# A change to a kernel

A Trainium2 kernel in raw Bass. Each change is traced through the code before it is run; then its result is given, and at the end why.

## The inputs

The reference program's inputs, by name, type and shape:

~~~text
L0_attn_x: float32 [2, 1024, 512]
L0_attn_Wqkv: float32 [512, 384]
L0_attn_bqkv: float32 [384]
L0_attn_Wo: float32 [128, 512]
L0_attn_bo: float32 [512]
L0_ffn_gate_qweight: int32 [64, 1376]
L0_ffn_gate_scales: float32 [4, 1376]
L0_ffn_gate_qzeros: int32 [4, 172]
L0_ffn_gate_g_idx: int32 [512]
L0_ffn_up_qweight: int32 [64, 1376]
L0_ffn_up_scales: float32 [4, 1376]
L0_ffn_up_qzeros: int32 [4, 172]
L0_ffn_up_g_idx: int32 [512]
L0_ffn_down_qweight: int32 [172, 512]
L0_ffn_down_scales: float32 [10, 512]
L0_ffn_down_qzeros: int32 [10, 64]
L0_ffn_down_g_idx: int32 [1376]
~~~

## The kernel

This version passes the check below. Parts that the changes do not touch are left out, as marked.

~~~python
from contextlib import ExitStack
import numpy as np
import concourse.bass as bass
from concourse import mybir
F32 = mybir.dt.float32
F32R = mybir.dt.float32r
BF16 = mybir.dt.bfloat16
I32 = mybir.dt.int32
ALU = mybir.AluOpType
ACT = mybir.ActivationFunctionType
AX_X = mybir.AxisListType.X
P = 128
TOKENS, HID, INTER = 2048, 512, 1376
PACK, BITS, GROUP = 8, 4, 128
ROWS = 512
ROUNDS = TOKENS // ROWS
RT = ROWS // P
KT = HID // P
NT = -(-INTER // P)
GK, GD = HID // GROUP, INTER // GROUP
HEAD = HID // 4
SEQ = 1024
QT = SEQ // P
EPS = 1e-5
SCALE = float(np.float32(1.0) / np.sqrt(np.float32(HEAD)))
PASSES = ((0, 0), (0, 1), (1, 0))
UNITS = 3 * NT
QSLOTS = 6
ITEM_QKV = UNITS
ITEM_O = UNITS + KT
ITEM_FFN = (0, UNITS + KT + 1)
Z_ROW = 32
FOLD = 64
D_TILES = 6
D_COLS = D_TILES * P
D_FROM = INTER - D_COLS
def width(i):
    return min(P, INTER - i * P)
def macaron(nc, x, w_qkv, b_qkv, w_o, b_o, packed, scales, zeros, g_idx, ident, shifts, groups, out):
    ctx = ExitStack()
    with ctx:
        at = [-(-nc.sbuf_base // 64) * 64]
        def place(name, shape, dtype, offset=None):
            size = int(np.prod(shape[1:])) * (2 if dtype == BF16 else 4)
            t = nc.alloc_sbuf_tensor_at(name, shape, dtype, offset=at[0] if offset is None else offset)
            if offset is None:
                at[0] += -(-size // 32) * 32
            return t
# ... lines 49 to 51 left out
        wd = place("wd", [P, NT, 2, HID], F32R)
        xT = place("xT", [P, 2, KT, ROWS], F32R)
        xn = place("xn", [P, RT, HID], F32)
        xres = place("xres", [P, RT, HID], F32)
        hs = place("hs", [P, 2, ROWS], F32)
        hT = place("hT", [P, 2, 2, ROWS], F32R)
        qs_at = at[0]
        qs = place("qs", [P, QSLOTS, KT, P], I32)
# ... lines 60 to 79 left out
        def scratch(name, shape, dtype):
            t = place(name, shape, dtype, free[0])
            free[0] += -(-int(np.prod(shape[1:])) * (2 if dtype == BF16 else 4) // 32) * 32
            return t
        SC = GK * INTER // P
        ZP = 16
        ZC = GK * INTER // PACK // ZP
        SP_D, SC_D = 8 * GD, HID // 8
        ZP_D, ZC_D = 4 * GD, HID // PACK // 4
# ... lines 89 to 101 left out
        def place_over(name, shape, dtype):
            t = place(name, shape, dtype, over[0])
            over[0] += int(np.prod(shape[1:])) * 4
            return t
# ... lines 106 to 109 left out
        kT = place_over("kT", [P, 2, SEQ], F32R)
        vt = place_over("vt", [P, ROWS], F32)
        v = place_over("v", [P, 2, QT, HEAD], F32R)
        pr = place_over("pr", [P, 2, SEQ], F32)
        pT = place_over("pT", [P, 2, 2, QT, 2 * P], F32R)
        oT = place_over("oT", [P, 2, 2, 2 * P], F32R)
        xT_odd = place_over("xT_odd", [P, 2, KT, ROWS], F32R)
        osb = place_over("osb", [P, 2, HID], F32)
        mx = place_over("mx", [P, QT], F32)
# ... lines 119 to 122 left out
        def x_rows(t):
            return xn_odd if isinstance(t, int) and t in (5, 7) else xn
        def x_turned(t):
            return xT_odd if isinstance(t, int) and t in (5, 7) else xT
        XN_LOADS = {6: 5, 7: 2, 8: 6}
        ps = ctx.enter_context(nc.psum_tensor("ps", [P, 8, 512], F32))
        TURN_BANK = (2, 3, 0, 1)
        Z_BANK, S_BANK, DOWN_BANK = 2, 3, 4
        def turn_bank(t, k):
            return 4 + k if isinstance(t, int) and t == 0 else TURN_BANK[k]
        PT_BANK, PV_BANK, OUT_BANK, VT_BANK = 2, 0, 1, 3
        V_BANK, Q_BANK, K_BANK = 4, 5, 6
        stream = nc.dram_tensor("stream", [2 * TOKENS, HID], F32, kind="Internal").ap()
        def sem(name):
            return ctx.enter_context(nc.semaphore(name))
# ... lines 138 to 148 left out
        s_silu, s_hhi, s_xhi, s_whi, s_qkvhi, s_exp, s_phi, s_ohi, s_out = (
            sem(n) for n in ("s_silu", "s_hhi", "s_xhi", "s_whi", "s_qkvhi", "s_exp", "s_phi", "s_ohi", "s_out"))
        s_h, s_hlo, s_xlo, s_sum, s_bn, s_var, s_ln, s_int, s_unp, s_wf, s_tab, s_oh = (
            sem(n) for n in ("s_h", "s_hlo", "s_xlo", "s_sum", "s_bn", "s_var", "s_ln", "s_int", "s_unp", "s_wf", "s_tab", "s_oh"))
        s_qkvlo, s_max, s_nmx, s_plo, s_olo, s_rinv, s_last = (
            sem(n) for n in ("s_qkvlo", "s_max", "s_nmx", "s_plo", "s_olo", "s_rinv", "s_last"))
        s_cst, s_cut, s_ohd, s_rstd, s_wlo, s_xb, s_att = (
            sem(n) for n in ("s_cst", "s_cut", "s_ohd", "s_rstd", "s_wlo", "s_xb", "s_att"))
        def by_dve(b, j):
            return b == 1 and j >= QT - 2
        def out_bank(b, j):
            return DOWN_BANK + j % 2 if by_dve(b, j) else OUT_BANK
        def f32(ap):
            return ap.bitcast(F32)
        def unit(u):
            return u % 3, u // 3
        def unit_view(u, flat):
            m, i = unit(u)
            if m == 2:
                return flat[0:width(i), :]
            return flat.rearrange("p (k c) -> p k c", k=KT)[:, :, 0:width(i)]
        def unit_weights(u, half):
            m, i = unit(u)
            if m == 2:
                return wd[0:width(i), i, half, :]
            return wgu[:, i, half, m, :, 0:width(i)]
        q_count = [0] * QSLOTS
        q_ready = {}
        for n in range(2 * UNITS):
            q_count[n % QSLOTS] += 16 * (1 if n % 3 == 2 else KT)
            q_ready[n] = q_count[n % QSLOTS]
        src_of = (x, stream[TOKENS:2 * TOKENS, :])
        dst_of = (stream[0:TOKENS, :], out)
        def row_tiles(dram, first):
            return dram[bass.ds(first, ROWS), :].rearrange("(r p) c -> p r c", p=P)
        def flat(ap, n_cols):
            return ap.rearrange("g n -> (g n)").rearrange("(p c) -> p c", c=n_cols)
        def table(eng, m, at_row=0):
            if m == 2:
                (_, _, _, parts, _, _, zb), dst, g, done = cuts[1], tab_d, GD, d_tab[3 if at_row else 2]
            else:
                (_, _, _, parts, _, _, zb), dst, g, done, at_row = cuts[0], tab_gu, GK, d_tab[m], FOLD * m
                parts, zb = parts[:, :, m * SC:(m + 1) * SC], zb[m * ZP:(m + 1) * ZP, :, :]
            for j in range(3):
                eng.dma_start(dst[at_row + j * g:at_row + (j + 1) * g, :], parts[:, j, :]).then_inc(done, 16)
            row = at_row + Z_ROW
            eng.dma_start(dst[row:row + g, :], zb.rearrange("p c j -> p (c j)")).then_inc(done, 16)
        def maker(eng, semaphore):
            made = [0]
            def step(*instructions):
                for make in instructions:
                    make().then_inc(semaphore, 1)
                    made[0] += 1
                eng.wait_ge(semaphore, made[0])
            return step
        CUT_STEPS, ZERO_STEPS = 5, PACK + 1
        def cut_scales(eng, step, sc, rest, rest2, parts, zq, zi, zb):
            step(lambda: eng.tensor_copy(parts[:, 0, :], sc))
            step(lambda: eng.tensor_tensor(out=rest, in0=sc, in1=parts[:, 0, :], op=ALU.subtract))
            step(lambda: eng.tensor_copy(parts[:, 1, :], rest))
            step(lambda: eng.tensor_tensor(out=rest2, in0=rest, in1=parts[:, 1, :], op=ALU.subtract))
            step(lambda: eng.tensor_copy(parts[:, 2, :], rest2))
        def unpack_zeros(eng, step, sc, rest, rest2, parts, zq, zi, zb):
            step(*(lambda j=j: eng.tensor_scalar(zi[:, :, j], zq, BITS * j, 15, ALU.logical_shift_right, ALU.bitwise_and)
                   for j in range(PACK)))
            step(lambda: eng.tensor_scalar(zb.rearrange("p c j -> p (c j)"), zi.rearrange("p c j -> p (c j)"),
                                           1.0, None, ALU.add))
        def clamp_and_compare(eng, step, cols, n_groups, which, dst):
            step(lambda: eng.tensor_scalar(idf[:, cols], idx[:, cols], -float(n_groups), n_groups - 1.0, ALU.max, ALU.min))
            step(lambda: eng.tensor_scalar(dst, idf[:, cols], grp[:, which + 2:which + 3], None, ALU.is_equal))
        def one_hot(eng, step, cols, which, dst):
            step(lambda: eng.scalar_tensor_tensor(out=dst, in0=idf[:, cols], scalar=grp[:, which:which + 1], in1=dst,
                                                  op0=ALU.is_equal, op1=ALU.add))
        GU_COLS, DOWN_COLS = slice(0, HID), slice(HID, HID + D_COLS)
        block = ctx.enter_context(nc.Block())
        @block.sync
        def _(sp):
            def load_round(dram, first, t):
                odd = x_rows(t) is xn_odd
                sp.wait_ge(s_turn, KT * (t - (1 if odd or t in (6, 8) else 0)) if isinstance(t, int) else KT * t)
                sp.dma_start(x_rows(t)[:, :, :], row_tiles(dram, first)).then_inc(d_xn_odd if odd else d_xn, 16)
            def load_residual(dram, first, t, slots=range(RT)):
                for r in slots:
                    row = first + r * P
                    sp.wait_ge(d_st[r], 16 * t)
                    sp.dma_start(xres[:, r, :], dram[bass.ds(row, P), :]).then_inc(d_res[r], 16)
            def load_units(phase, units):
                for u in units:
                    n = UNITS * phase + u
                    m, i = unit(u)
                    s = n % QSLOTS
                    if u >= QSLOTS:
                        sp.wait_ge(s_int, n - QSLOTS + 1)
                    kt = range(1) if m == 2 else range(KT)
                    for k in kt:
                        if m == 2:
                            rows = packed[2][i * 16:i * 16 + width(i) // PACK, :]
                            dst = unit_view(u, qs[:, s, :, :].rearrange("p k c -> p (k c)"))
                        else:
                            rows = packed[m][k * 16:(k + 1) * 16, i * P:i * P + width(i)]
                            dst = qs[:, s, k, 0:width(i)]
                        n_rows, n_cols = rows.shape
                        src = rows.rearrange("r (o c) -> r o c", o=1).to_broadcast([n_rows, PACK, n_cols])
                        sp.dma_start(dst, src).then_inc(d_q[s], 16)
            def store_round(dram, first, f):
                for r in range(RT):
                    row = first + r * P
                    count = RT * f + r + 1
                    if not isinstance(count, int):
                        count = sp.to_reg(count)
                        sp.wait_ge(s_tab, 5)
                    sp.wait_ge(s_sum, count)
                    sp.dma_start(dram[bass.ds(row, P), :], xres[:, r, :]).then_inc(d_st[r], 16)
            (sc_gu, _, _, parts_gu, zq_gu, _, zb_gu), (sc_d, _, _, parts_d, zq_d, _, zb_d) = cuts
            for m in range(2):
                sp.dma_start(sc_gu[:, m * SC:(m + 1) * SC], flat(scales[m], SC)).then_inc(d_cut_gu, 16)
            for m in range(2):
                sp.dma_start(zq_gu[m * ZP:(m + 1) * ZP, :], flat(zeros[m], ZC)).then_inc(d_cut_gu, 16)
            sp.dma_start(sc_d, flat(scales[2], SC_D)).then_inc(d_cut_d, 16)
            sp.dma_start(zq_d, flat(zeros[2], ZC_D)).then_inc(d_cut_d, 16)
            sp.dma_start(grp[:, :], groups).then_inc(d_small, 16)
            sp.dma_start(shift[:, :], shifts).then_inc(d_small, 16)
            sp.dma_start(idt[:, :], ident).then_inc(d_small, 16)
            load_units(0, [0])
            sp.wait_ge(s_tab, CUT_STEPS + ZERO_STEPS)
            table(sp, 1)
            load_units(0, [1, 2])
            sp.wait_ge(s_cut, CUT_STEPS)
            sp.wait_ge(s_tab, CUT_STEPS + 2 * ZERO_STEPS)
            table(sp, 2)
            load_units(0, [3])
            table(sp, 2, FOLD)
            def ffn(phase):
                src, dst = (x, stream[TOKENS:2 * TOKENS, :])[phase], (stream[0:TOKENS, :], out)[phase]
                t0, f0 = 8 * phase, 4 * phase
                load_round(src, ROWS, t0 + 1)
                if phase == 0:
                    for r in range(RT):
                        sp.dma_start(xres[:, r, :], src[r * P:(r + 1) * P, :]).then_inc(d_res[r], 16)
                    load_units(0, range(4, UNITS))
                else:
                    load_residual(src, 0, t0)
                    load_units(1, range(QSLOTS, UNITS))
                store_round(dst, 0, f0)
                with sp.Fori(0, ROUNDS - 2) as before:
                    c = before + 1
                    load_round(src, ROWS * (c + 1), t0 + c + 1)
                    load_residual(src, ROWS * c, t0 + c)
                    store_round(dst, ROWS * c, f0 + c)
                c = ROUNDS - 1
                if phase == 0:
                    load_round(stream, 0, t0 + ROUNDS)
                load_residual(src, ROWS * c, t0 + c)
                if phase == 0:
                    for k in range(KT):
                        item = ITEM_QKV + k
                        sp.wait_ge(s_wlo, item - 1)
                        sp.dma_start(wf[:, item % 2, 0:3 * HEAD], w_qkv[k * P:(k + 1) * P, :]).then_inc(d_wf[item % 2], 16)
                    sp.wait_ge(s_up, NT * c + 4)
                    load_round(stream, ROWS, 5)
                    sp.wait_ge(s_up, NT * c + 6)
                    sp.wait_ge(s_wlo, ITEM_O - 1)
                    sp.dma_start(wf[:, ITEM_O % 2, :], w_o).then_inc(d_wo, 16)
                    sp.dma_start(bo[:, :], b_o.rearrange("(o n) -> o n", o=1).to_broadcast([P, HID])).then_inc(d_bo, 16)
                store_round(dst, ROWS * c, f0 + c)
            ffn(0)
            for b in range(2):
                t = 4 + 2 * b
                base = 2 * ROWS * b
                if b == 0:
                    load_round(stream, base + 2 * ROWS, t + 2)
                load_residual(stream, base, t)
                if b == 0:
                    load_round(stream, base + 3 * ROWS, t + 3)
                else:
                    sp.wait_ge(s_qkv, 3 * ROUNDS)
                    load_units(1, range(QSLOTS))
                def store(j):
                    if by_dve(b, j):
                        sp.wait_ge(s_last, j - QT + 3)
                    else:
                        sp.wait_ge(s_att, QT * b + j + 1)
                    row = TOKENS + base + j * P
                    sp.dma_start(stream[row:row + P, :], xres[:, j % RT, :]).then_inc(d_st[j % RT], 16)
                store(0)
                for j in range(1, RT):
                    store(j)
                    load_residual(stream, base + ROWS, t + 1, [j - 1])
                load_residual(stream, base + ROWS, t + 1, [RT - 1])
                if b == 0:
                    load_round(stream, TOKENS, t + 4)
                for j in range(RT, QT):
                    store(j)
            ffn(1)
            for r in range(RT):
                sp.wait_ge(d_st[r], 16 * 3 * ROUNDS)
        @block.tensor
        def _(pe):
            def product(bank_ap, lhs, rhs, first, last):
                for n, (a, b) in enumerate(PASSES):
                    mm = pe.matmul(bank_ap, lhs(a), rhs(b), start=first and n == 0, stop=last and n == 2)
                return mm
            def turn(t, kts):
                for k in kts:
                    for r in range(RT):
                        mm = pe.transpose(ps[:, turn_bank(t, k), r * P:(r + 1) * P], x_rows(t)[:, r, k * P:(k + 1) * P],
                                          idt[:, :])
                    mm.then_inc(s_turn, 1)
            def gate_up(i, m, pair, kts=range(KT), by_tile=False):
                w = width(i)
                for k in kts:
                    if by_tile:
                        pe.wait_ge(s_xlo, k + 1)
                    mm = product(ps[0:w, 2 * pair + m, :], lambda h: wgu[:, i, h, m, k, 0:w], lambda h: xT[:, h, k, :],
                                 k == 0, k == KT - 1)
                if k == KT - 1:
                    mm.then_inc((s_gate, s_up)[m], 1)
            def down(i, n):
                w = width(i)
                pe.wait_ge(s_hlo, n + 1)
                for r in range(RT):
                    mm = product(ps[:, DOWN_BANK + r, :], lambda h: hT[0:w, i % 2, h, r * P:(r + 1) * P],
                                 lambda h: wd[0:w, i, h, :], i == 0, i == NT - 1)
                mm.then_inc(s_down, 1)
            def scales_zeros(phase, u):
                if u >= UNITS:
                    return
                m, i = unit(u)
                w = width(i)
                if u:
                    if phase == 0 and u in (2, 3 * D_TILES + 2):
                        if u == 2:
                            pe.wait_ge(s_oh, 4)
                        pe.wait_ge(d_tab[2 if u == 2 else 3], 64)
                    pe.wait_ge(s_wf, UNITS * phase + u)
                g = (GK, GK, GD)[m]
                row = FOLD if m == 1 or (m == 2 and i >= D_TILES) else 0
                for rows, bank in ((slice(row + Z_ROW, row + Z_ROW + g), Z_BANK), (slice(row, row + 3 * g), S_BANK)):
                    if m == 2:
                        col = i * P - (D_FROM if row else 0)
                        mm = pe.matmul(ps[0:w, bank, :], oh_d[rows, col:col + w], tab_d[rows, :], start=True, stop=True)
                    else:
                        for k in range(KT):
                            mm = pe.matmul(ps[:, bank, k * P:k * P + w], oh_gu[rows, k * P:(k + 1) * P],
                                           tab_gu[rows, i * P:i * P + w], start=True, stop=True)
                mm.then_inc(s_sz, 1)
            def ffn_round(phase, c, dequant, turn_next):
                f, t, item = 4 * phase + c, 8 * phase + c, ITEM_FFN[phase]
                if dequant and phase == 0:
                    pe.wait_ge(d_tab[1], 64)
                    scales_zeros(phase, 1)
                else:
                    pe.wait_ge(s_xlo, KT * (t + 1))
                for i in range(NT):
                    n = NT * f + i
                    pair = 0 if dequant else i % 2
                    if dequant:
                        pe.wait_ge(s_wlo, item + 3 * i + 1)
                        if i:
                            pe.wait_ge(s_h, n)
                    elif i >= 2:
                        pe.wait_ge(s_h, n - 1)
                    if dequant and i == 0:
                        for m in range(2):
                            if m:
                                pe.wait_ge(s_wlo, item + 2)
                            for half in range(2):
                                gate_up(0, m, pair, (2 * half, 2 * half + 1), by_tile=phase == 0 and m == 0)
                                scales_zeros(phase, 2 + 2 * m + half)
                        continue
                    gate_up(i, 0, pair)
                    if dequant:
                        scales_zeros(phase, 3 * i + 3)
                        pe.wait_ge(s_wlo, item + 3 * i + 2)
                    gate_up(i, 1, pair)
                    if dequant:
                        scales_zeros(phase, 3 * i + 4)
                    if i == 0:
                        continue
                    if i == NT - 1:
                        break
                    if i == 1:
                        if not dequant:
                            pe.wait_ge(s_sum, RT * f)
                        elif phase:
                            pe.wait_ge(s_last, 2)
                    if dequant:
                        pe.wait_ge(s_wlo, item + 3 * (i - 1) + 3)
                    down(i - 1, n - 1)
                    if dequant:
                        scales_zeros(phase, 3 * i + 5)
                n = NT * f + NT - 1
                if turn_next:
                    pe.wait_ge(s_ln, RT * (t + 2))
                    if dequant:
                        pe.wait_ge(s_wf, UNITS * (phase + 1))
                    else:
                        pe.wait_ge(s_h, n)
                    turn(t + 1, (0, 1))
                if dequant:
                    pe.wait_ge(s_wlo, item + UNITS)
                down(NT - 2, n - 1)
                if turn_next:
                    pe.wait_ge(s_h, n + 1)
                    turn(t + 1, (2, 3))
                down(NT - 1, n)
            def qkv_product(a, j, bank):
                src = x_turned(4 + a)
                for k in range(KT):
                    if j == 2:
                        pe.wait_ge(s_xlo, KT * (4 + a) + k + 1)
                    mm = product(ps[:, bank, :], lambda h: wq[:, h, k, j * HEAD:(j + 1) * HEAD], lambda h: src[:, h, k, :],
                                 k == 0, k == KT - 1)
                mm.then_inc(s_qkv, 1)
            def qkv(a):
                t = 4 + a
                if a == 0:
                    pe.wait_ge(s_ln, RT * (t + 2))
                    pe.wait_ge(s_xlo, KT * (t + 1))
                    turn(t + 1, range(KT))
                    pe.wait_ge(s_sum, RT * ROUNDS - 3)
                    pe.wait_ge(s_wlo, ITEM_O)
                if a % 2:
                    pe.wait_ge(s_qkvhi, 4 * (a - 1) + 1)
                if a != 2:
                    qkv_product(a, 2, V_BANK)
                if a:
                    pe.wait_ge(s_ln, RT * (t + 2))
                    turn(t + 1, (0, 1))
                else:
                    pe.wait_ge(s_sum, RT * ROUNDS)
                if a % 2:
                    pe.wait_ge(s_qkvlo, 3 * (a - 1) + 1)
                qkv_product(a, 0, Q_BANK)
                if a % 2:
                    pe.wait_ge(s_qkvlo, 3 * (a - 1) + 2)
                qkv_product(a, 1, K_BANK)
                if a:
                    turn(t + 1, (2, 3))
                pe.wait_ge(s_qkvhi, 4 * a + 1)
                pe.wait_ge(s_xlo, KT * (t + 1) + 2)
                for r in range(RT):
                    mm = pe.transpose(ps[:, VT_BANK, r * P:(r + 1) * P], vt[:, r * P:(r + 1) * P], idt[:, :])
                mm.then_inc(s_vturn, 1)
            def score(b, j):
                m = QT * b + j
                if j >= 2:
                    pe.wait_ge(s_exp, m - 1)
                for half in range(2):
                    mm = product(ps[:, 4 + 2 * (j % 2) + half, :], lambda h: qT[:, h, j * P:(j + 1) * P],
                                 lambda h: kT[:, h, half * 512:(half + 1) * 512], True, True)
                mm.then_inc(s_score, 1)
            def turn_p(b, j):
                m = QT * b + j
                pe.wait_ge(s_exp, m + 1)
                for half in range(2):
                    if j:
                        pe.wait_ge(s_plo, 2 * m + half - 1)
                    for k in range(4):
                        c = half * 4 + k
                        mm = pe.transpose(ps[:, PT_BANK + half, k * P:(k + 1) * P], pr[:, j % 2, c * P:(c + 1) * P], idt[:, :])
                    mm.then_inc(s_pturn, 1)
            def pv(b, g):
                pe.wait_ge(s_plo, 2 * QT * b + 4 * g + 4)
                if g:
                    pe.wait_ge(s_olo, 4 * b + g)
                for c in range(QT):
                    mm = product(ps[:, PV_BANK, 0:2 * P], lambda h: v[:, h, c, :], lambda h: pT[:, g % 2, h, c, :],
                                 c == 0, c == QT - 1)
                mm.then_inc(s_pv, 1)
            def project(b, j):
                g = j // 2
                pe.wait_ge(s_olo, 4 * b + g + 1)
                if j and not by_dve(b, j):
                    pe.wait_ge(s_out, QT * b + j)
                product(ps[:, out_bank(b, j), :], lambda h: oT[:, g % 2, h, (j % 2) * P:(j % 2 + 1) * P],
                        lambda h: wo[:, h, :], True, True).then_inc(s_proj, 1)
            pe.wait_ge(d_tab[0], 64)
            pe.wait_ge(s_oh, 3)
            scales_zeros(0, 0)
            pe.wait_ge(d_small, 48)
            pe.wait_ge(s_ln, RT)
            turn(0, range(KT))
            ffn_round(0, 0, True, True)
            with pe.Fori(1, ROUNDS) as c:
                ffn_round(0, c, False, True)
            for b in range(2):
                qkv(2 * b)
                qkv(2 * b + 1)
                pe.wait_ge(s_qkvlo, 3 * (2 * b + 1) + 2)
                score(b, 0)
                score(b, 1)
                pe.wait_ge(s_qkvlo, 3 * (2 * b + 2))
                pe.wait_ge(s_xlo, KT * (7 + 2 * b))
                for g in range(QT // 2):
                    turn_p(b, 2 * g)
                    if g < 3:
                        score(b, 2 * g + 2)
                    if g:
                        if g == 1:
                            pe.wait_ge(s_wlo, ITEM_O + 1)
                        project(b, 2 * g - 2)
                    turn_p(b, 2 * g + 1)
                    if g < 3:
                        score(b, 2 * g + 3)
                    if g:
                        project(b, 2 * g - 1)
                    if b and g == 3:
                        pe.wait_ge(s_plo, 4 * QT)
                        scales_zeros(1, 0)
                    pv(b, g)
                if b:
                    scales_zeros(1, 1)
                else:
                    pe.wait_ge(s_exp, QT)
                    qkv_product(2, 2, V_BANK)
                project(b, QT - 2)
                project(b, QT - 1)
                if b == 0:
                    pe.wait_ge(s_out, QT)
            pe.wait_ge(s_out, 2 * QT - 2)
            ffn_round(1, 0, True, True)
            with pe.Fori(1, ROUNDS - 1) as c:
                ffn_round(1, c, False, True)
            ffn_round(1, ROUNDS - 1, False, False)
        @block.scalar
        def _(act):
            def x_hi(t, kts=range(KT)):
                for k in kts:
                    act.wait_ge(s_turn, KT * t + k + 1)
                    act.activation(x_turned(t)[:, 0, k, :], ps[:, turn_bank(t, k), :], ACT.Copy).then_inc(s_xhi, 1)
            def w_hi(phase, u):
                if u >= UNITS:
                    return
                item = ITEM_FFN[phase] + u
                act.wait_ge(s_wf, UNITS * phase + u + 1)
                act.activation(unit_weights(u, 0), unit_view(u, wf[:, item % 2, :]), ACT.Copy).then_inc(s_whi, 1)
            def ffn_round(phase, c, dequant, turn_next, last_of_first=False):
                f, t = 4 * phase + c, 8 * phase + c
                if dequant and phase == 0:
                    w_hi(phase, 0)
                    w_hi(phase, 1)
                for i in range(NT):
# ... lines 592 to 605 left out
                    if dequant:
                        w_hi(phase, 3 * i + 4)
                        w_hi(phase, 3 * i + 5)
                    if last_of_first and 1 <= i <= KT:
                        slot = (ITEM_QKV + i - 1) % 2
                        act.wait_ge(d_wf[slot], 16 * ((i + 1) // 2))
# ... lines 612 to 633 left out
            def p_hi(b, j):
                m, g = QT * b + j, j // 2
                for half in range(2):
                    act.wait_ge(s_pturn, 2 * m + half + 1)
                    if g >= 2 and j % 2 == 0 and half == 0:
                        act.wait_ge(s_pv, 4 * b + g - 1)
                    act.activation(pT[:, g % 2, 0, 4 * half:4 * half + 4, (j % 2) * P:(j % 2 + 1) * P],
                                   ps[:, PT_BANK + half, :].rearrange("p (k c) -> p k c", k=4), ACT.Copy).then_inc(s_phi, 1)
            def exp(b, j):
                m = QT * b + j
                act.wait_ge(s_nmx, m + 1)
                if j >= 2:
                    act.wait_ge(s_pturn, 2 * m - 2)
                act.activation(pr[:, j % 2, :], ps[:, 4 + 2 * (j % 2):6 + 2 * (j % 2), :].rearrange("p a c -> p (a c)"), ACT.Exp,
                               bias=nmx[:, j:j + 1], scale=SCALE, accum_out=sums[:, j:j + 1]).then_inc(s_exp, 1)
            def scaled(b, j):
                m = QT * b + j
                act.wait_ge(s_rinv, m + 1)
                act.wait_ge(s_proj, m + 1)
                if m >= 2:
                    act.wait_ge(s_att, m - 1)
                act.activation(osb[:, j % 2, :], ps[:, OUT_BANK, :], ACT.Copy, scale=rinv[:, j:j + 1]).then_inc(s_out, 1)
            def v_bias(a):
                act.wait_ge(s_qkv, 3 * a + 1)
                act.activation(vt[:, :], ps[:, V_BANK, :], ACT.Identity, bias=bqkv[:, 2:3]).then_inc(s_qkvhi, 1)
            for b in range(2):
                for half in range(2):
                    a = 2 * b + half
                    if a == 0:
                        x_hi(5)
# ... lines 664 to 667 left out
                    for j, (dst, bank) in enumerate(((qT, Q_BANK), (kT, K_BANK))):
                        act.wait_ge(s_qkv, 3 * a + j + 2)
                        act.activation(dst[:, 0, half * ROWS:(half + 1) * ROWS], ps[:, bank, :], ACT.Identity,
                                       bias=bqkv[:, j:j + 1]).then_inc(s_qkvhi, 1)
                    if a:
                        x_hi(5 + a, (2, 3))
                    act.wait_ge(s_vturn, a + 1)
                    act.activation(v[:, 0, 4 * half:4 * half + 4, :].rearrange("p c d -> p (c d)"), ps[:, VT_BANK, :], ACT.Copy)\
                        .then_inc(s_qkvhi, 1)
                exp(b, 0)
                exp(b, 1)
                for g in range(QT // 2):
# ... lines 680 to 687 left out
                    if g:
                        scaled(b, 2 * g - 1)
                    if b and g == 3:
                        w_hi(1, 0)
                    act.wait_ge(s_pv, 4 * b + g + 1)
# ... lines 693 to 707 left out
        def _(dve):
            def ln_stats(t, tiles, n_load=None):
                if n_load is not None:
                    dve.wait_ge(d_xn_odd if x_rows(t) is xn_odd else d_xn, 16 * n_load)
                for r in tiles:
                    if isinstance(t, int) and t == 0:
                        dve.wait_ge(d_x0[r], 16)
                    dve.bn_stats(stats[:, r, :], x_rows(t)[:, r, :]).then_inc(s_bn, 1)
            def ln_var(t):
                dve.wait_ge(s_bn, RT * (t + 1))
                dve.memset(spare[:, :], 0.0)
                for r in range(RT):
                    aggr = dve.bn_aggr(mv[:, r, :], stats[:, r, :])
                aggr.then_inc(s_var, 1)
                dve.wait_ge(s_var, 2 * t + 1)
                dve.tensor_scalar(rstd[:, :], mv[:, :, 1], EPS, None, ALU.add).then_inc(s_var, 1)
            def ln_apply(t, tiles):
                dve.wait_ge(s_rstd, t + 1)
                for r in tiles:
                    dve.tensor_scalar(x_rows(t)[:, r, :], x_rows(t)[:, r, :], mv[:, r, 0:1], rstd[:, r:r + 1],
                                      ALU.subtract, ALU.mult).then_inc(s_ln, 1)
            def x_lo(t, kts=range(KT)):
                dst = x_turned(t)
                for k in kts:
                    dve.wait_ge(s_xhi, KT * t + k + 1)
                    dve.tensor_tensor(out=dst[:, 1, k, :], in0=ps[:, turn_bank(t, k), :], in1=f32(dst[:, 0, k, :]),
                                      op=ALU.subtract).then_inc(s_xlo, 1)
            def unpack(phase, u):
                if u >= UNITS:
                    return
                n = UNITS * phase + u
                s = n % QSLOTS
                dve.wait_ge(d_q[s], q_ready[n])
                flat = unit_view(u, qs[:, s, :, :].rearrange("p k c -> p (k c)"))
                dve.tensor_scalar(flat, flat, shift[0:flat.shape[0], 0:1], 15, ALU.logical_shift_right,
                                  ALU.bitwise_and).then_inc(s_unp, 1)
# ... lines 744 to 758 left out
            def ffn_round(phase, c, dequant, turn_next, last_of_first=False):
                f, t = 4 * phase + c, 8 * phase + c
                if dequant and phase == 0:
                    dequantise(phase, 1)
                    dve.wait_ge(s_ohd, 2)
                    one_hot(dve, compare, DOWN_COLS, 1, oh_d[:, :])
                for i in range(NT):
                    n = NT * f + i
                    w = width(i)
                    pair = 0 if dequant else i % 2
                    if dequant:
                        for u in (2, 3, 4) if i == 0 else (3 * i + 3,):
                            dequantise(phase, u)
                    dve.wait_ge(s_up, n + 1)
                    dve.wait_ge(s_silu, n + 1)
                    dve.tensor_tensor(out=hs[0:w, i % 2, :], in0=hs[0:w, i % 2, :], in1=ps[0:w, 2 * pair + 1, :],
                                      op=ALU.mult).then_inc(s_h, 1)
                    if dequant and i:
                        dequantise(phase, 3 * i + 4)
                    if turn_next:
                        if i in (2, 3):
                            ln_stats(t + 1, (2 * i - 4, 2 * i - 3), (c + 1 if phase == 0 else c + 7) if i == 2 else None)
                        if i == 4:
                            ln_var(t + 1)
                        if i in (5, 6):
                            ln_apply(t + 1, (2 * i - 10, 2 * i - 9))
                    if last_of_first:
                        if i in (7, 8):
                            ln_stats(5, (2 * i - 14, 2 * i - 13), 1 if i == 7 else None)
                        if i == 9:
                            ln_var(5)
                        if i == 10:
                            ln_apply(5, range(RT))
                    dve.wait_ge(s_hhi, n + 1)
                    dve.tensor_tensor(out=hT[0:w, i % 2, 1, :], in0=hs[0:w, i % 2, :], in1=f32(hT[0:w, i % 2, 0, :]),
                                      op=ALU.subtract).then_inc(s_hlo, 1)
                    if dequant:
                        dequantise(phase, 3 * i + 5)
                if turn_next:
                    x_lo(t + 1)
                dve.wait_ge(s_down, NT * (f + 1))
                for r in range(RT):
                    dve.wait_ge(d_res[r], 16 * (t + 1))
                    dve.scalar_tensor_tensor(out=xres[:, r, :], in0=ps[:, DOWN_BANK + r, :], scalar=0.5, in1=xres[:, r, :],
                                             op0=ALU.mult, op1=ALU.add).then_inc(s_sum, 1)
            dve.wait_ge(d_cut_gu, 64)
            tables = maker(dve, s_tab)
            cut_scales(dve, tables, *cuts[0])
            unpack_zeros(dve, tables, *cuts[0])
            ln_stats(0, range(RT))
            ln_var(0)
            dve.wait_ge(d_small, 48)
            dve.wait_ge(d_idx_gu, 32)
            compare = maker(dve, s_oh)
            clamp_and_compare(dve, compare, GU_COLS, GK, 0, oh_gu[:, :])
            one_hot(dve, compare, GU_COLS, 0, oh_gu[:, :])
            dve.wait_ge(d_cut_d, 32)
            unpack_zeros(dve, tables, *cuts[1])
            ln_apply(0, range(RT))
            unpack(0, 0)
            dequantise(0, 0)
            x_lo(0)
            ffn_round(0, 0, True, True)
            with dve.Fori(1, ROUNDS - 1) as c:
                ffn_round(0, c, False, True)
            ffn_round(0, ROUNDS - 1, False, True, last_of_first=True)
            def maximum(b, j):
                m = QT * b + j
                dve.wait_ge(s_score, m + 1)
                dve.reduce_max(mx[:, j:j + 1], ps[:, 4 + 2 * (j % 2):6 + 2 * (j % 2), :].rearrange("p a c -> p (a c)"), AX_X)\
                    .then_inc(s_max, 1)
                dve.wait_ge(s_max, m + 1)
                dve.tensor_scalar(nmx[:, j:j + 1], mx[:, j:j + 1], -SCALE, None, ALU.mult).then_inc(s_nmx, 1)
            def p_lo(b, j):
                m, g = QT * b + j, j // 2
                for half in range(2):
                    dve.wait_ge(s_phi, 2 * m + half + 1)
                    at_ = (slice(4 * half, 4 * half + 4), slice((j % 2) * P, (j % 2 + 1) * P))
                    dve.tensor_tensor(out=pT[:, g % 2, 1, at_[0], at_[1]],
                                      in0=ps[:, PT_BANK + half, :].rearrange("p (k c) -> p k c", k=4),
                                      in1=f32(pT[:, g % 2, 0, at_[0], at_[1]]), op=ALU.subtract).then_inc(s_plo, 1)
            def inverse(b, j):
                dve.wait_ge(s_exp, QT * b + j + 1)
                dve.reciprocal(rinv[:, j:j + 1], sums[:, j:j + 1]).then_inc(s_rinv, 1)
            def total(b, j):
                m = QT * b + j
                dve.wait_ge(s_rinv, m + 1)
                dve.wait_ge(s_proj, m + 1)
                dve.wait_ge(s_xb, m + 1)
                dve.scalar_tensor_tensor(out=xres[:, j % RT, :], in0=ps[:, out_bank(b, j), :], scalar=rinv[:, j:j + 1],
                                         in1=xres[:, j % RT, :], op0=ALU.mult, op1=ALU.add).then_inc(s_last, 1)
            def qk_lo(a, j, dst, bank):
                dve.wait_ge(s_qkvhi, 4 * a + j + 2)
                cols = slice(a % 2 * ROWS, (a % 2 + 1) * ROWS)
                dve.scalar_tensor_tensor(out=dst[:, 1, cols], in0=ps[:, bank, :], scalar=bqkv[:, j:j + 1],
                                         in1=f32(dst[:, 0, cols]), op0=ALU.add, op1=ALU.subtract).then_inc(s_qkvlo, 1)
            for b in range(2):
                for half in range(2):
                    a = 2 * b + half
                    t = 6 + a if a < 3 else None
                    x_lo(5 + a, (0, 1) if a else range(KT))
                    qk_lo(a, 0, qT, Q_BANK)
                    if t:
                        ln_stats(t, range(RT), XN_LOADS[t])
                    qk_lo(a, 1, kT, K_BANK)
                    if a:
                        x_lo(5 + a, (2, 3))
                    dve.wait_ge(s_qkvhi, 4 * a + 4)
                    rows_ = slice(4 * half, 4 * half + 4)
                    dve.tensor_tensor(out=v[:, 1, rows_, :].rearrange("p c d -> p (c d)"), in0=ps[:, VT_BANK, :],
                                      in1=f32(v[:, 0, rows_, :]).rearrange("p c d -> p (c d)"), op=ALU.subtract)\
                        .then_inc(s_qkvlo, 1)
                    if t and half == 0:
                        ln_var(t)
                        ln_apply(t, range(RT))
                maximum(b, 0)
                maximum(b, 1)
                for g in range(QT // 2):
                    p_lo(b, 2 * g)
                    if g < 3:
                        maximum(b, 2 * g + 2)
                    p_lo(b, 2 * g + 1)
                    inverse(b, 2 * g)
                    inverse(b, 2 * g + 1)
                    if g < 3:
                        maximum(b, 2 * g + 3)
                    if t and g == 1:
                        ln_var(t)
                    if b and g == 3:
                        unpack(1, 0)
                        dequantise(1, 0)
                    dve.wait_ge(s_ohi, 4 * b + g + 1)
                    dve.tensor_tensor(out=oT[:, g % 2, 1, :], in0=ps[:, PV_BANK, 0:2 * P], in1=f32(oT[:, g % 2, 0, :]),
                                      op=ALU.subtract).then_inc(s_olo, 1)
                    if t and g == 2:
                        ln_apply(t, range(RT))
                if b:
                    dequantise(1, 1)
                    total(b, QT - 2)
                    total(b, QT - 1)
            ffn_round(1, 0, True, True)
            with dve.Fori(1, ROUNDS - 1) as c:
                ffn_round(1, c, False, True)
            ffn_round(1, ROUNDS - 1, False, False)
        @block.gpsimd
        def _(pool):
            def deviation(t):
                pool.wait_ge(s_var, 2 * (t + 1))
                pool.tensor_tensor(out=rstd[:, :], in0=rstd[:, :], in1=mhalf[:, :], op=ALU.pow).then_inc(s_rstd, 1)
            def w_lo(phase, u):
                if u >= UNITS:
                    return
                item = ITEM_FFN[phase] + u
                pool.wait_ge(s_whi, item + 1)
                pool.tensor_tensor(out=unit_weights(u, 1), in0=unit_view(u, wf[:, item % 2, :]),
                                   in1=f32(unit_weights(u, 0)), op=ALU.subtract).then_inc(s_wlo, 1)
            pool.memset(mhalf[:, :], -0.5).then_inc(s_cst, 1)
            pool.wait_ge(s_cst, 1)
            pool.wait_ge(d_cut_d, 32)
            cut_scales(pool, maker(pool, s_cut), *cuts[1])
            deviation(0)
            pool.wait_ge(d_small, 48)
            pool.wait_ge(d_idx_d, 32)
            clamp_and_compare(pool, maker(pool, s_ohd), DOWN_COLS, GD, 1, oh_d[:, :])
            def ffn(phase):
                for u in range(UNITS):
                    if u == 16:
                        deviation(8 * phase + 1)
                    w_lo(phase, u)
                with pool.Fori(1, ROUNDS - 1) as c:
                    deviation(8 * phase + 1 + c)
            ffn(0)
            for k in range(KT):
                pool.wait_ge(s_whi, ITEM_QKV + k + 1)
                pool.tensor_tensor(out=wq[:, 1, k, :], in0=wf[:, (ITEM_QKV + k) % 2, 0:3 * HEAD], in1=f32(wq[:, 0, k, :]),
                                   op=ALU.subtract).then_inc(s_wlo, 1)
            deviation(4)
            deviation(5)
            pool.wait_ge(s_whi, ITEM_O + 1)
            pool.tensor_tensor(out=wo[:, 1, :], in0=wf[:, ITEM_O % 2, :], in1=f32(wo[:, 0, :]), op=ALU.subtract).then_inc(s_wlo, 1)
            pool.wait_ge(d_bo, 16)
            def add_bias(b, tiles):
                for j in tiles:
                    r = j % RT
                    pool.wait_ge(d_res[r], 16 * (5 + 2 * b + j // RT))
                    pool.tensor_tensor(out=xres[:, r, :], in0=xres[:, r, :], in1=bo[:, :], op=ALU.add).then_inc(s_xb, 1)
            def total(b, j):
                pool.wait_ge(s_out, QT * b + j + 1)
                pool.tensor_tensor(out=xres[:, j % RT, :], in0=xres[:, j % RT, :], in1=osb[:, j % 2, :], op=ALU.add)\
                    .then_inc(s_att, 1)
            for b in range(2):
                deviation(6 + 2 * b)
                add_bias(b, range(RT))
                if b == 0:
                    deviation(7)
                for j in range(QT):
                    if not by_dve(b, j):
                        pool.wait_ge(s_xb, QT * b + j + 1)
                        total(b, j)
                    if 1 <= j <= RT:
                        add_bias(b, [j - 1 + RT])
            ffn(1)
def kernel(**inputs):
    import concourse.bacc as bacc
    from concourse.bass_utils import run_bass_kernel_spmd
    nc = bacc.Bacc("TRN2", target_bir_lowering=False, num_devices=1)
    arrays = {}
    def take(name, a):
        a = np.ascontiguousarray(a)
        arrays[name] = a
        return nc.dram_tensor(name, a.shape, mybir.dt.from_np(a.dtype), kind="ExternalInput").ap()
# ... lines 970 to 975 left out
    out = nc.dram_tensor("out_0", (TOKENS, HID), F32, kind="ExternalOutput").ap()
# ... lines 977 to 984 left out
~~~

## The check

Each version is built for the chip and then run in the instruction-level simulator with its race detector on. The run must end, and the outputs must be finite and agree with the reference within bounds. A version can fail by a data race, a semaphore race, a deadlock, NaN or inf, wrong values, a read of memory that it has not written, or a refusal by the build. The simulator fills memory that was never written with NaN and refuses most reads of bytes that still belong to an earlier tile.

## Change 1, to the kernel above

~~~diff
--- before.py
+++ after.py
@@ -306,6 +306,7 @@
                         sp.dma_start(wf[:, item % 2, 0:3 * HEAD], w_qkv[k * P:(k + 1) * P, :]).then_inc(d_wf[item % 2], 16)
                     sp.wait_ge(s_up, NT * c + 4)
                     load_round(stream, ROWS, 5)
+                    load_round(stream, 2 * ROWS, 6)
                     sp.wait_ge(s_up, NT * c + 6)
                     sp.wait_ge(s_wlo, ITEM_O - 1)
                     sp.dma_start(wf[:, ITEM_O % 2, :], w_o).then_inc(d_wo, 16)
@@ -315,8 +316,6 @@
             for b in range(2):
                 t = 4 + 2 * b
                 base = 2 * ROWS * b
-                if b == 0:
-                    load_round(stream, base + 2 * ROWS, t + 2)
                 load_residual(stream, base, t)
                 if b == 0:
                     load_round(stream, base + 3 * ROWS, t + 3)
@@ -857,8 +856,13 @@
                     a = 2 * b + half
                     t = 6 + a if a < 3 else None
                     x_lo(5 + a, (0, 1) if a else range(KT))
+                    if t and half == 0:
+                        ln_stats(t, range(RT), XN_LOADS[t])
+                        ln_var(t)
                     qk_lo(a, 0, qT, Q_BANK)
-                    if t:
+                    if t and half == 0:
+                        ln_apply(t, range(RT))
+                    elif t:
                         ln_stats(t, range(RT), XN_LOADS[t])
                     qk_lo(a, 1, kT, K_BANK)
                     if a:
@@ -868,9 +872,6 @@
                     dve.tensor_tensor(out=v[:, 1, rows_, :].rearrange("p c d -> p (c d)"), in0=ps[:, VT_BANK, :],
                                       in1=f32(v[:, 0, rows_, :]).rearrange("p c d -> p (c d)"), op=ALU.subtract)\
                         .then_inc(s_qkvlo, 1)
-                    if t and half == 0:
-                        ln_var(t)
-                        ln_apply(t, range(RT))
                 maximum(b, 0)
                 maximum(b, 1)
                 for g in range(QT // 2):
~~~

### Trace

1. Hunks.
 - SP, `ffn(0)`: adds `load_round(stream, 2 * ROWS, 6)` after load 5 and ahead of the `w_o`/`b_o` loads. It touches `xn`, `d_xn`, `s_turn` and stream rows 1024..1535.
 - SP, attention: removes that load at b=0.
 - DVE, before `qk_lo(a, 0, ...)`: adds `ln_stats` and `ln_var` for half 0 (`stats`, `spare`, `mv`, `rstd`, `s_bn`, `s_var`).
 - DVE, after it: adds `ln_apply` for half 0 (`xn`, `s_ln`); half 1 keeps `ln_stats` there.
 - DVE, end of half: removes `ln_var` and `ln_apply`.

2. Is the DRAM source of load 6 complete? Rows 1024..1535 are stored in round c=2. Earlier on SP, `load_residual(src, ROWS * c, t0 + c)` with c=3 waits `d_st[r] >= 48` for all four r, which covers three full stores per slot. Round 2 has landed. Load 7 needs round 3 and still follows `load_residual(stream, base, 4)`, which waits 64.

3. Is `xn` free? For t=6 the wait is `s_turn >= KT * 5 = 20`. Turns 0..4 each give four, so 20 means that the last transpose of x4 is complete. Those transposes waited on `s_ln >= 20`, so the DVE writes lie before them. x5 goes to `xn_odd`. No reader of `xn` remains.

4. Load counts. Loads 1, 2, 3, 4 give `d_xn` = 16, 32, 48, 64; load 6 gives 80, matching `XN_LOADS[6] = 5`. Load 8 gives 96. The wait for 64 by `ln_stats(4)` precedes turn 4, so increments of load 6 cannot fill it.

5. Can the wait for 20 block SP on its own later work? `turn(4, (2, 3))` waits `s_h >= n + 1 = 44`. Round 3 needs its residuals only at the sums, and they are already issued. The QKV weights are issued earlier. `ln_stats(5)` at i=7 needs load 5, issued just before load 6. The final sums follow turn 4, so `store_round` can still come later. In the printed lines nothing before `s_h = 44` needs `w_o`, `b_o` or the round 3 stores.

6. One consumer is hidden: ACT's wait for `d_wo` and the high half of `wo` are not printed. Were that wait placed in an ACT iteration before the last silu, `w_o` would wait for turn 4, turn 4 for `s_h = 44`, and that for ACT. Pool takes `ITEM_O` only after `deviation(5)`, whose `ln_var(5)` is at i=9, and PE needs it only at g=1 of attention. Both suit a late cut but do not fix its place. No cycle is shown.

7. DVE at a=0. `ln_stats(6)` raises `s_bn` from 24 to 28, and `ln_var(6)` waits `RT * 7 = 28`. `s_var` goes 12, 13, 14; the internal wait is 13 and `deviation(6)` waits 14. `ln_apply(6)` waits `s_rstd >= 7`. `mv` and `rstd` were last read by `ln_apply(5)`, ahead of the `bn_stats` whose `s_bn` count `ln_var(6)` waits for before it overwrites them. The read after write on `stats` and `mv` carries semaphore waits, which the skill requires on VectorE.

8. Does holding `qk_lo(0, 1)` behind `ln_apply(6)` form a cycle? Pool reaches `deviation(6)` after `s_whi >= ITEM_O + 1` and `d_bo`. The previous order already required that chain before turn 6, hence before ACT's `x_hi(6)`. Within a=0, ACT's bias copies and `v` copy need `s_qkv` and `s_vturn`; PE's `vt` transposes need `s_qkvhi >= 1` and `s_xlo >= 22`. `x_lo(5)` has brought `s_xlo` to 24 before the new block. None needs `qk_lo(0, 1)`.

9. a=1: `elif t` runs `ln_stats(7)` after `ln_var(6)` has consumed `stats`; `s_bn` becomes 32. `ln_var(7)` stays at g=1 and `ln_apply(7)` at g=2, leaving `s_ln` 32.

10. a=2, t=8. `d_xn >= 96` needs load 8, whose wait is `s_turn >= 28`, reached by turn 6; it is issued during b=0. Pool reaches `deviation(8)` after `total(0, 7)`, which needs `s_out >= 8`. PE waits `s_out >= QT` before b=1, and `x_lo(7)` comes after that, so the chain is already met when DVE arrives. `s_bn` reaches 36, `s_var` 18, `s_ln` 36. Turn 7 asks 32 and turn 8 asks 36. a=3 has t=None and skips both branches.

11. PSUM. The moved operations touch SBUF only. PE refills Q_BANK and K_BANK at a=1 and a=3 only after `s_qkvlo >= 3(a-1)+1` and `+2`, so the later `qk_lo` reads remain protected.

12. Weighing: races, counts and values close. The riskiest new access is the early DMA into `xn`, closed by `s_turn >= 20`, with its source closed by `d_st[r] >= 48`. The residual risk is a deadlock through the unprinted `d_wo` wait. The forecast is a pass.

Verdict before the run: it passes the check (chance of passing: 68 in 100).

### Result

The version failed with a data race.

~~~text
PsumBankConflict: PSUM bank conflict (core 0): PE WRITE(ps) and the earlier DVE READ(ps) both use PSUM bank 3, partitions 0-31, and nothing orders them: the earlier instruction is DVE instruction #355 and engine PE is only synchronized with DVE instructions through #353.
Prior Instruction I-6015 : DVE TensorTensor wait:S[s_qkvhi]>=4 out=[dt.float32r@v_95_set+1024:[[2048, 128], [1, 512]]] in=[dt.float32@ps_set+1536:[[4096, 128], [1, 512]], dt.float32@v_95_set:[[2048, 128], [1, 512]]] op=AluOpType.subtract  update:S[s_qkvlo]++1
Current Instruction I-2013 :  PE Matmult out=[dt.float32@ps_set+1536:[[4096, 128], [1, 128]]] in=[dt.float32@idt_63_set:[[128, 128], [1, 128]], dt.float32@xn_52_set+128:[[2048, 128], [1, 128]]] start_tensor_calc=True stop_tensor_calc=True is_transpose=True tile_size=(128, 128) tile_position=(0, 0) 
~~~

## Trying a fix

DVE's `TensorTensor`, I-6015, waits `s_qkvhi` >= 4 and reads PSUM bank 3: it forms the low half of `v` at a=0. PE's I-2013 reads `xn` at column 128 and writes the same bank: it belongs to `turn(6, (0, 1))` at a=1, with k=1 and `TURN_BANK[1]` = 3 = `VT_BANK`. PE's only guard is `s_ln` >= 28. That count used to come after the `v` subtraction; the added `ln_apply(t, range(RT))` behind `qk_lo(a, 0, qT, Q_BANK)` now supplies it before. The same slip lies at a=3, where `ln_apply(8)` gives 36 before the `v` subtraction of a=2. With the banks kept as they are, a repair has to order the turn after that subtraction, whose increment makes `s_qkvlo` 3a. A wait before the turn keeps both the early load and the early normalisation.

~~~diff
--- before.py
+++ after.py
@@ -473,4 +473,5 @@
                     qkv_product(a, 2, V_BANK)
                 if a:
+                    pe.wait_ge(s_qkvlo, 3 * a)
                     pe.wait_ge(s_ln, RT * (t + 2))
                     turn(t + 1, (0, 1))
~~~

The waits ask for 3, 6 and 9, the counts after the `v` subtraction of the preceding half, so bank 3 is free at a=1 and a=3. That subtraction needs only the `vt` transposes, already issued on PE, and ACT's copy, so no cycle appears; at a=2 the count is already met. Banks 0 and 1 at a=3 are covered by `s_xlo` >= 32 in the V product. A hidden second fault in attention remains possible, though the printed counts close. Chance of passing: 90 in 100.

The patched version passed the check.

The run confirms that a wait for `s_qkvlo` 3a ahead of the turn ends the conflict; the patched version was not run on a chip. It cures the fault, at a = 3 too. The wait at a = 2 is redundant. Bank 2's transposes are held with bank 3's, an overlap given up. "needs only the `vt` transposes" is too narrow: in DVE's queue the subtraction also follows `ln_apply` and `qk_lo(a, 1, kT, K_BANK)`.

## Why change 1 failed

The rule comes from the message and the Trainium skill: accesses of two engines to one bank and quadrant must be ordered. Before the change, the in-order VectorE queue gave that order, because the `s_ln` count that admits the turn was raised behind the `v` subtraction. A chip would be exposed too: collision error 1004, or `v` residues computed from transposed `xn`.

The trace in hindsight. Step 11 went wrong. It says "The moved operations touch SBUF only" and then checks only `Q_BANK` and `K_BANK`. It assumed that moving operations confined to SBUF cannot affect PSUM, although their increment of `s_ln` is what admits `turn(6, (0, 1))` to its banks.

Step 8 listed what comes before and after the moved block, but asked only whether a cycle arises, not which earlier DVE reads `s_ln >= 28` used to stand for. PE's waits on `s_qkvlo` at `a = 1` were there to be checked: those for 1 and 2 come after the turn, and even 2 does not cover the `v` subtraction.

Step 10 counted the 36 that admits `turn(8, (0, 1))` and looked at no bank. Step 12 was therefore wrong to say that the races close and to name only the deadlock as a residual risk. The counts in steps 2 to 5, 7, 9 and 10 hold on recount.

To carry over. When an instruction that increments a semaphore moves ahead of others on its in-order engine, list every wait on that semaphore and check which of the overtaken reads or writes the wait covered, PSUM banks included, even if the moved instruction touches only SBUF.
